# Layer-1 polymax attention: computing the polynomial from SBUF operands only, and releasing the score banks to TensorE after ScalarE's reads

A Trainium2 kernel in raw Bass, reviewed for correctness before it was run.

## The reference

~~~python
import numpy as np
import jax
import jax.numpy as jnp
def _softmax(x, axis=-1):
    return jax.nn.softmax(x, axis=axis)
def _gelu(x):
    return jax.nn.gelu(x, approximate=True)
def _silu(x):
    return jax.nn.silu(x)
def _sigmoid(x):
    return jax.nn.sigmoid(x)
def _layernorm(x, axis=-1, eps=1e-05):
    m = jnp.mean(x, axis=axis, keepdims=True)
    v = jnp.var(x, axis=axis, keepdims=True)
    return (x - m) / jnp.sqrt(v + eps)
def _scatter_add(tgt, idx, src, axis=0):
    return tgt.at[idx].add(src)
def _segment_sum(src, seg, n):
    return jax.ops.segment_sum(src, seg, n)
kernel_name = 'mk_vit_tower_d2_tok_img1024_r4_3082a7'
def setup_inputs(seed: int=0):
    np.random.seed(seed)
    _w = jnp.asarray
    def _rec_inputs():
        import jax
        import jax.numpy as jnp
        _rk = jax.random.key(seed)
        x = -0.00016672 + 0.999947 * jax.random.normal(jax.random.fold_in(_rk, 1), (64, 3, 128, 128), jnp.float32)
        return x
    x = _rec_inputs()
    def _L0_tok_setup():
        import jax, jax.numpy as jnp
        import numpy as np
        B, C, H, W_IMG = (64, 3, 96, 96)
        P = 16
        EMBED = 256
        PATCH_DIM = C * P * P
        key = jax.random.key(seed)
        k1, k2 = jax.random.split(key)
        x = jax.random.normal(k1, (B, C, H, W_IMG), dtype=jnp.float32)
        W = jax.random.normal(k2, (PATCH_DIM, EMBED), dtype=jnp.float32) * (1.0 / np.sqrt(PATCH_DIM))
        b = jnp.zeros((EMBED,), dtype=jnp.float32)
        return {'x': x, 'W': W, 'b': b}
    _L0_tok_all = _L0_tok_setup()
    _L0_tok_in = {k: v for k, v in _L0_tok_all.items() if k in ('W', 'b')}
    del _L0_tok_all
    def _L0_attn_setup():
        import jax, jax.numpy as jnp
        import numpy as np
        B, L, E, H = (4, 256, 256, 16)
        D = E // H
        SPARSITY = 0.4
        NEG_INF = jnp.float32(-1e+30)
        key = jax.random.key(seed)
        ks = jax.random.split(key, 8)
        s = 0.02
        return {'hidden_states': jax.random.normal(ks[0], (B, L, E), jnp.float32), 'qkv_w': jax.random.normal(ks[1], (3 * E, E), jnp.float32) * s, 'qkv_b': jax.random.normal(ks[2], (3 * E,), jnp.float32) * s, 'r_w1': jax.random.normal(ks[3], (E // 4, E), jnp.float32) * s, 'r_b1': jax.random.normal(ks[4], (E // 4,), jnp.float32) * s, 'r_w2': jax.random.normal(ks[5], (H, E // 4), jnp.float32) * s, 'r_b2': jax.random.normal(ks[6], (H,), jnp.float32) * s}
    _L0_attn_all = _L0_attn_setup()
    _L0_attn_in = {k: v for k, v in _L0_attn_all.items() if k in ('qkv_w', 'qkv_b', 'r_w1', 'r_b1', 'r_w2', 'r_b2')}
    del _L0_attn_all
    def _L0_ffn_setup():
        import jax, jax.numpy as jnp
        import numpy as np
        E = 8
        G = 4
        LG = 2
        TOPK = 2
        ROUTE_SCALE = 1.0
        def _grouped_mm(x, w, counts):
            counts = counts.astype(jnp.int32)
            if hasattr(jax.lax, 'ragged_dot'):
                return jax.lax.ragged_dot(x, w, counts)
            offs = jnp.cumsum(counts)
            eid = jnp.searchsorted(offs, jnp.arange(x.shape[0]), side='right')
            oh = jax.nn.one_hot(eid, w.shape[0], dtype=x.dtype)
            return jnp.einsum('nd,ne,edh->nh', x, oh, w)
        key = jax.random.key(seed)
        ks = jax.random.split(key, 8)
        bs, slen, dim, hid, shid = (2, 512, 256, 128, 256)
        std = 0.02
        return {'x': jax.random.normal(ks[0], (bs, slen, dim), jnp.float32), 'w_gate': jax.random.normal(ks[1], (E, dim), jnp.float32) * std, 'w1': jax.random.normal(ks[2], (E, dim, hid), jnp.float32) * std, 'w2': jax.random.normal(ks[3], (E, hid, dim), jnp.float32) * std, 'w3': jax.random.normal(ks[4], (E, dim, hid), jnp.float32) * std, 'sw1': jax.random.normal(ks[5], (shid, dim), jnp.float32) * std, 'sw2': jax.random.normal(ks[6], (dim, shid), jnp.float32) * std, 'sw3': jax.random.normal(ks[7], (shid, dim), jnp.float32) * std, 'expert_bias': jnp.zeros((E,), jnp.float32)}
    _L0_ffn_all = _L0_ffn_setup()
    _L0_ffn_in = {k: v for k, v in _L0_ffn_all.items() if k in ('w_gate', 'w1', 'w2', 'w3', 'sw1', 'sw2', 'sw3', 'expert_bias')}
    del _L0_ffn_all
    def _L1_attn_setup():
        import math
        import jax, jax.numpy as jnp
        import numpy as np
        N_HEAD = 16
        X_INT = -100.0
        Y_INT = 1.0
        POWER = 2
        DIVISOR = 1000.0
        def polymax(x):
            m = Y_INT / X_INT
            lin_cond = (x >= X_INT) & (x <= 0)
            x_lin = jnp.where(lin_cond, x, 0.0)
            lin = jnp.where(lin_cond, m * x_lin + Y_INT, 0.0)
            pos_cond = x > 0
            x_pos = jnp.where(pos_cond, x, 0.0)
            poly = jnp.where(pos_cond, x_pos ** POWER + Y_INT, 0.0)
            return (poly + lin) / DIVISOR
        key = jax.random.key(seed)
        k1, k2, k3 = jax.random.split(key, 3)
        B, T, C = (2, 512, 256)
        x = jax.random.normal(k1, (B, T, C), dtype=jnp.float32)
        W_attn = jax.random.normal(k2, (C, 3 * C), dtype=jnp.float32) * (1.0 / math.sqrt(C))
        W_proj = jax.random.normal(k3, (C, C), dtype=jnp.float32) * (1.0 / math.sqrt(C))
        return {'x': x, 'W_attn': W_attn, 'W_proj': W_proj}
    _L1_attn_all = _L1_attn_setup()
    _L1_attn_in = {k: v for k, v in _L1_attn_all.items() if k in ('W_attn', 'W_proj')}
    del _L1_attn_all
    def _L1_ffn_setup():
        import jax, jax.numpy as jnp
        import numpy as np
        EPS = 1e-08
        def _ternary_linear(x, w):
            alpha = jnp.mean(jnp.abs(w))
            w_t = jnp.sign(w) * (jnp.abs(w) > 0.5 * alpha).astype(w.dtype)
            w_q = w + jax.lax.stop_gradient(w_t - w)
            d = x.shape[-1]
            rms = jnp.sqrt(jnp.sum(x * x, axis=-1, keepdims=True)) / jnp.sqrt(jnp.asarray(d, x.dtype))
            x_norm = x / (rms + EPS)
            return jnp.einsum('bsd,fd->bsf', x_norm, w_q)
        key = jax.random.key(seed)
        k1, k2, k3 = jax.random.split(key, 3)
        d_model, d_ff = (256, 1024)
        B, S = (4, 1024)
        x = jax.random.normal(k1, (B, S, d_model), dtype=jnp.float32)
        w_up = jax.random.normal(k2, (d_ff, d_model), dtype=jnp.float32) * 0.02
        w_down = jax.random.normal(k3, (d_model, d_ff), dtype=jnp.float32) * 0.02
        return {'x': x, 'w_up': w_up, 'w_down': w_down}
    _L1_ffn_all = _L1_ffn_setup()
    _L1_ffn_in = {k: v for k, v in _L1_ffn_all.items() if k in ('w_up', 'w_down')}
    del _L1_ffn_all
    return {'x': x, 'L0_tok_W': _L0_tok_in['W'], 'L0_tok_b': _L0_tok_in['b'], 'L0_attn_qkv_w': _L0_attn_in['qkv_w'], 'L0_attn_qkv_b': _L0_attn_in['qkv_b'], 'L0_attn_r_w1': _L0_attn_in['r_w1'], 'L0_attn_r_b1': _L0_attn_in['r_b1'], 'L0_attn_r_w2': _L0_attn_in['r_w2'], 'L0_attn_r_b2': _L0_attn_in['r_b2'], 'L0_ffn_w_gate': _L0_ffn_in['w_gate'], 'L0_ffn_w1': _L0_ffn_in['w1'], 'L0_ffn_w2': _L0_ffn_in['w2'], 'L0_ffn_w3': _L0_ffn_in['w3'], 'L0_ffn_sw1': _L0_ffn_in['sw1'], 'L0_ffn_sw2': _L0_ffn_in['sw2'], 'L0_ffn_sw3': _L0_ffn_in['sw3'], 'L0_ffn_expert_bias': _L0_ffn_in['expert_bias'], 'L1_attn_W_attn': _L1_attn_in['W_attn'], 'L1_attn_W_proj': _L1_attn_in['W_proj'], 'L1_ffn_w_up': _L1_ffn_in['w_up'], 'L1_ffn_w_down': _L1_ffn_in['w_down']}
def reference(x, L0_tok_W, L0_tok_b, L0_attn_qkv_w, L0_attn_qkv_b, L0_attn_r_w1, L0_attn_r_b1, L0_attn_r_w2, L0_attn_r_b2, L0_ffn_w_gate, L0_ffn_w1, L0_ffn_w2, L0_ffn_w3, L0_ffn_sw1, L0_ffn_sw2, L0_ffn_sw3, L0_ffn_expert_bias, L1_attn_W_attn, L1_attn_W_proj, L1_ffn_w_up, L1_ffn_w_down):
    import jax
    import jax.numpy as jnp
    def _L0_tok_ref(x, W, b):
        import jax, jax.numpy as jnp
        import numpy as np
        B, C, H, W_IMG = (64, 3, 96, 96)
        P = 16
        EMBED = 256
        PATCH_DIM = C * P * P
        Bn, Cn, Hn, Wn = x.shape
        gh, gw = (Hn // P, Wn // P)
        patches = x.reshape(Bn, Cn, gh, P, gw, P)
        patches = patches.transpose(0, 2, 4, 1, 3, 5)
        patches = patches.reshape(Bn, gh * gw, Cn * P * P)
        return jnp.einsum('bnd,de->bne', patches, W) + b
    def _L0_attn_ref(hidden_states, qkv_w, qkv_b, r_w1, r_b1, r_w2, r_b2):
        import jax, jax.numpy as jnp
        import numpy as np
        B, L, E, H = (4, 256, 256, 16)
        D = E // H
        SPARSITY = 0.4
        NEG_INF = jnp.float32(-1e+30)
        bsz, tgt_len, embed_dim = hidden_states.shape
        qkv = (hidden_states @ qkv_w.T + qkv_b).reshape(bsz, tgt_len, 3, H, D)
        qkv = jnp.transpose(qkv, (2, 0, 3, 1, 4))
        q, k, v = (qkv[0], qkv[1], qkv[2])
        h1 = jax.nn.relu(hidden_states @ r_w1.T + r_b1)
        routing_logits = jax.nn.sigmoid(h1 @ r_w2.T + r_b2)
        routing_scores = jax.nn.sigmoid(routing_logits)
        attn = jnp.einsum('bhqd,bhkd->bhqk', q, k) / jnp.sqrt(jnp.float32(D))
        k_keep = max(1, int(tgt_len * SPARSITY))
        rs_t = jnp.transpose(routing_scores, (0, 2, 1))
        _, top_idx = jax.lax.top_k(rs_t, k_keep)
        keep = jnp.zeros((bsz, H, tgt_len), dtype=bool)
        keep = keep.at[jnp.arange(bsz)[:, None, None], jnp.arange(H)[None, :, None], top_idx].set(True)
        sparse = jnp.where(keep[:, :, None, :], attn, NEG_INF)
        w = jax.nn.softmax(sparse.astype(jnp.float32), axis=-1).astype(q.dtype)
        out = jnp.einsum('bhqk,bhkd->bhqd', w, v)
        out = jnp.transpose(out, (0, 2, 1, 3)).reshape(bsz, tgt_len, embed_dim)
        return out
    def _L0_ffn_ref(x, w_gate, w1, w2, w3, sw1, sw2, sw3, expert_bias):
        import jax, jax.numpy as jnp
        import numpy as np
        E = 8
        G = 4
        LG = 2
        TOPK = 2
        ROUTE_SCALE = 1.0
        def _grouped_mm(x, w, counts):
            counts = counts.astype(jnp.int32)
            if hasattr(jax.lax, 'ragged_dot'):
                return jax.lax.ragged_dot(x, w, counts)
            offs = jnp.cumsum(counts)
            eid = jnp.searchsorted(offs, jnp.arange(x.shape[0]), side='right')
            oh = jax.nn.one_hot(eid, w.shape[0], dtype=x.dtype)
            return jnp.einsum('nd,ne,edh->nh', x, oh, w)
        bs, slen, dim = x.shape
        xf = x.reshape(-1, dim)
        N = xf.shape[0]
        logits = xf @ w_gate.T
        scores = jax.nn.softmax(logits.astype(jnp.float32), axis=-1)
        original = scores
        s = (scores + expert_bias).reshape(N, G, E // G)
        group_scores = jax.lax.top_k(s, 2)[0].sum(-1)
        top_groups = jax.lax.top_k(group_scores, LG)[1]
        keep = jnp.zeros((N, G), bool).at[jnp.arange(N)[:, None], top_groups].set(True)
        masked = jnp.where(keep[:, :, None], s, -jnp.inf).reshape(N, E)
        topk_idx = jax.lax.top_k(masked, TOPK)[1]
        weights = (jnp.take_along_axis(original, topk_idx, axis=1) * ROUTE_SCALE).astype(x.dtype)
        counts = jnp.bincount(topk_idx.reshape(-1), length=E)
        flat_idx = topk_idx.reshape(-1)
        routed_in = xf[flat_idx]
        routed_in = (routed_in.astype(jnp.float32) * weights.reshape(-1, 1)).astype(x.dtype)
        h = jax.nn.silu(_grouped_mm(routed_in, w1, counts)) * _grouped_mm(routed_in, w3, counts)
        routed_out = _grouped_mm(h, w2, counts)
        shared = jax.nn.silu(xf @ sw1.T) * (xf @ sw3.T) @ sw2.T
        out = shared.at[flat_idx].add(routed_out)
        return out.reshape(bs, slen, dim)
    def _L1_attn_ref(x, W_attn, W_proj):
        import math
        import jax, jax.numpy as jnp
        import numpy as np
        N_HEAD = 16
        X_INT = -100.0
        Y_INT = 1.0
        POWER = 2
        DIVISOR = 1000.0
        def polymax(x):
            m = Y_INT / X_INT
            lin_cond = (x >= X_INT) & (x <= 0)
            x_lin = jnp.where(lin_cond, x, 0.0)
            lin = jnp.where(lin_cond, m * x_lin + Y_INT, 0.0)
            pos_cond = x > 0
            x_pos = jnp.where(pos_cond, x, 0.0)
            poly = jnp.where(pos_cond, x_pos ** POWER + Y_INT, 0.0)
            return (poly + lin) / DIVISOR
        B, T, C = x.shape
        H = N_HEAD
        hd = C // H
        qkv = x @ W_attn
        q, k, v = jnp.split(qkv, 3, axis=-1)
        q = q.reshape(B, T, H, hd).transpose(0, 2, 1, 3)
        k = k.reshape(B, T, H, hd).transpose(0, 2, 1, 3)
        v = v.reshape(B, T, H, hd).transpose(0, 2, 1, 3)
        att = jnp.einsum('bhid,bhjd->bhij', q, k) * (1.0 / math.sqrt(hd))
        causal = jnp.tril(jnp.ones((T, T), dtype=bool))
        att = jnp.where(causal[None, None], att, -jnp.inf)
        att = polymax(att)
        y = jnp.einsum('bhij,bhjd->bhid', att, v)
        y = y.transpose(0, 2, 1, 3).reshape(B, T, C)
        return y @ W_proj
    def _L1_ffn_ref(x, w_up, w_down):
        import jax, jax.numpy as jnp
        import numpy as np
        EPS = 1e-08
        def _ternary_linear(x, w):
            alpha = jnp.mean(jnp.abs(w))
            w_t = jnp.sign(w) * (jnp.abs(w) > 0.5 * alpha).astype(w.dtype)
            w_q = w + jax.lax.stop_gradient(w_t - w)
            d = x.shape[-1]
            rms = jnp.sqrt(jnp.sum(x * x, axis=-1, keepdims=True)) / jnp.sqrt(jnp.asarray(d, x.dtype))
            x_norm = x / (rms + EPS)
            return jnp.einsum('bsd,fd->bsf', x_norm, w_q)
        h = jax.nn.gelu(_ternary_linear(x, w_up), approximate=False)
        return _ternary_linear(h, w_down)
    h = _L0_tok_ref(x, L0_tok_W, L0_tok_b)
    h = h + _L0_attn_ref(_layernorm(h, axis=-1), L0_attn_qkv_w, L0_attn_qkv_b, L0_attn_r_w1, L0_attn_r_b1, L0_attn_r_w2, L0_attn_r_b2)
    h = h + _L0_ffn_ref(_layernorm(h, axis=-1), L0_ffn_w_gate, L0_ffn_w1, L0_ffn_w2, L0_ffn_w3, L0_ffn_sw1, L0_ffn_sw2, L0_ffn_sw3, L0_ffn_expert_bias)
    h = h + _L1_attn_ref(_layernorm(h, axis=-1), L1_attn_W_attn, L1_attn_W_proj)
    h = h + _L1_ffn_ref(_layernorm(h, axis=-1), L1_ffn_w_up, L1_ffn_w_down)
    return h
_drawn_inputs = setup_inputs
def setup_inputs(seed=0):
    import zlib
    import numpy as np
    out = dict(_drawn_inputs(seed))
    spreads = {'L0_tok_b': (0.0, 0.1), 'L0_ffn_expert_bias': (0.0, 0.696)}
    factors = {'L0_attn_qkv_b': 2.693,
     'L0_attn_r_b1': 4.347,
     'L0_ffn_w_gate': 8.0,
     'L0_ffn_w1': 5.468,
     'L0_ffn_w2': 5.026,
     'L0_ffn_w3': 4.73,
     'L0_ffn_sw1': 3.636,
     'L0_ffn_sw2': 3.607,
     'L0_ffn_sw3': 3.601,
     'L1_attn_W_attn': 4.519,
     'L1_attn_W_proj': 4.489}
    for name, (base, spread) in spreads.items():
        noise = np.random.default_rng([zlib.crc32(name.encode()), seed]).standard_normal(out[name].shape)
        drawn = base * np.exp(spread * noise) if base else spread * noise
        out[name] = jnp.asarray(drawn.astype(out[name].dtype))
    for name, factor in factors.items():
        out[name] = (out[name] * factor).astype(out[name].dtype)
    return out
~~~

## The kernel before

This version passed the check below.

Parts that the change does not touch are left out, as marked.

~~~python
from contextlib import ExitStack
import numpy as np
import concourse.bass as bass
from concourse import mybir
ALU = mybir.AluOpType
ACT = mybir.ActivationFunctionType
AX = mybir.AxisListType
F32 = mybir.dt.float32
BF16 = mybir.dt.bfloat16
F16 = mybir.dt.float16
P = 128
SLOTS = 8
IMGS = 8
L = 64
TILES = 4
TOK = IMGS * L
E = 256
C = E // P
NH = 16
HD = E // NH
HP = NH // 2
KEEP = int(L * 0.4)
KP = 6
NX = 8
HID = 128
FF = 1024
NF = FF // P
NEG = -1e30
EPS = 1e-5
VW = HD + 1
BIG = 3e38
WS = 1024.0
HS = 32.0
SETUP_V = 9 + IMGS + 4
TOP = 2 * (KEEP // 8) + 4
TAKEN = -4.0
def build(nc, x, tokW, tokb, wqkv, bqk, bv, rW1, rb1, rW2, rb2, gateW, eb, w1, w3, w2, s1, s3, s2,
          wat, wpr, wup, wdn, ident, par, sel, delta, rev64, cmask, ridx, iota64, rev8, out):
    with ExitStack() as ctx:
        def sb(name, shape, dt=F32):
            return ctx.enter_context(nc.sbuf_tensor(name, shape, dt))
        def sem(name):
            return ctx.enter_context(nc.semaphore(name))
        PS = ctx.enter_context(nc.psum_tensor("PS", [P, 8, 512], F32))
        PF = PS[:, :, :].rearrange("p b n -> p (b n)")
# ... lines 46 to 67 left out
        H = sb("H", [P, SLOTS * TILES, E])
# ... lines 69 to 96 left out
        NT = SLOTS * TILES
        CH = 2 * NT
        RB = CH // 4
# ... lines 100 to 110 left out
        AC = [sb("AT", [P, 64]), sb("CT", [P, 64])]
# ... lines 112 to 120 left out
        PH = PS[:, 0:2, :].rearrange("p b n -> p (b n)").bitcast(F16)
        racc = sb("racc", [64, HID]); gm = sb("gm", [64, HID]); gT = sb("gT", [P, 64])
        UP_BANKS = (4, 6, 7, 5)
# ... lines 124 to 150 left out
        F = Pm
        relu_s = (th, hs)
        lin = (u, late)
        diag = PT[:, 0, 0:2, :].rearrange("p k n -> p (k n)")
        diag_out = PT[:, 1, :, :].rearrange("p (t k) n -> p t (k n)", t=TILES)
# ... lines 156 to 170 left out
        cnt_mm, cnt_ok, dn_mm, embed_mm, embed_out, f0_ok = sems("cnt_mm cnt_ok dn_mm embed_mm embed_out f0_ok")
        f2_ok, g_ok, gate_mm, gex_ok, gh_out, gl_ok = sems("f2_ok g_ok gate_mm gex_ok gh_out gl_ok")
        gl_out, gm_ok, gT_mm, gT_ok, h1_mm, h1_out, h2_ok = sems("gl_out gm_ok gT_mm gT_ok h1_mm h1_out h2_ok")
        h3_ok, h4_ok, h5_ok, high_w, hs_ok, hs_split, k_mm = sems("h3_ok h4_ok h5_ok high_w hs_ok hs_split k_mm")
        k_out, keep_ok, lg_ok, lin_ok, loaded_A, loaded_B = sems("k_out keep_ok lg_ok lin_ok loaded_A loaded_B")
        loaded_embed, loaded_experts, loaded_wat, low_w = sems("loaded_embed loaded_experts loaded_wat low_w")
        mb_ok, msq_ok, oh_ok, oh_prev_ok, ohT_mm, ohT_ok = sems("mb_ok msq_ok oh_ok oh_prev_ok ohT_mm ohT_ok")
# ... lines 178 to 212 left out
        LAST = SLOTS - 1
# ... lines 214 to 242 left out
        def _(pe):
            PASSES = ((0, 0), (1, 0), (0, 1))
# ... lines 245 to 302 left out
            def image_values(j):
# ... lines 304 to 310 left out
                m.then_inc(v_mm, 1)
            def image_scores(t, left, right, hb):
                for b in range(2):
                    for c in range(C):
                        for i in range(4):
                            at, r = t * P + b * L, slice(32 * i, 32 * i + 32)
                            m = pe.matmul(PS[b * L:(b + 1) * L, i, hb + c * P:hb + (c + 1) * P],
                                          left[r, c, at:at + L], right[r, c, :, at:at + L],
                                          start=False, stop=True, tile_position=(32 * i, b * L),
                                          skip_group_check=True)
                return m
            def scores(g, pair):
# ... lines 323 to 328 left out
                for t in (2 * pair, 2 * pair + 1):
                    hb = (t % 2) * 256
                    for i in range(4):
                        pe.matmul(PS[:, i, hb:hb + 256], selb[:, t, :], mb[:, 4 * i:4 * i + 4, :],
                                  start=True, stop=False, skip_group_check=True)
                    image_scores(t, qT, kM, hb).then_inc(s_mm, 1)
            def weights_T(g, t, half):
                if half == 0:
# ... lines 337 to 356 left out
                values(g, 0, 0)
                weights_T(g, 1, 0)
                values(g, 0, 1)
                weights_T(g, 1, 1)
                if nxt:
                    pe.wait_ge(pt_out, 2 * (TILES * g + 1) + 1)
                    embed(g + 1, (0,))
                values(g, 1, 0)
                values(g, 1, 1)
                if nxt:
                    embed(g + 1, (1, 2, 3))
                    pe.wait_ge(embed_out, 2 * g + 3)
            def attend_second(g, turn):
                weights_T(g, 2, 0)
                if not isinstance(g, int):
                    pe.wait_ge(embed_out, 2 * g + 4)
                weights_T(g, 2, 1)
                values(g, 2, 0)
                weights_T(g, 3, 0)
                values(g, 2, 1)
                weights_T(g, 3, 1)
                pe.wait_ge(pt_out, 2 * (TILES * g + 3) + 1)
                turn(0)
                values(g, 3, 0)
                values(g, 3, 1)
                turn(1)
            def turn2(g, last):
                if last:
                    pe.wait_ge(Bq_out, 2)
                else:
                    pe.wait_ge(q_out, 2 * g + 4)
                transpose_in(g, xn2, 6, xn2_ok, xT2_mm)
            def A4(g, last):
                if last:
                    pe.wait_ge(Bk_out, 4)
                else:
                    pe.wait_ge(rt1, g + 2)
                pe.wait_ge(xT2_v, 2 * g + 1)
                if last:
                    pe.wait_ge(x8_ok, 2)
                two_T([(5, s1_h, 0, a_mm), (6, s3_h, 0, b_mm)], (x4_hi, x4_lo), xT2_a, xT2_v, g)
                if not last:
                    pe.wait_ge(h1_out, g + 2)
                for t in range(TILES):
                    m = rows_product(PS[:, 4, t * NX:(t + 1) * NX], (x4_hi, x4_lo), slice(t * P, (t + 1) * P),
                                     gateW_h, slice(0, NX), C)
                m.then_inc(gate_mm, 1)
                proj_T(7, s1_h, P, (x4_hi, x4_lo), a_mm)
                pe.wait_ge(lg_ok, g + 1)
                proj_T(4, s3_h, P, (x4_hi, x4_lo), b_mm)
                if not last:
                    scores(g + 1, 0)
                pe.wait_ge(hs_split, 4 * g + 4)
                for t in range(TILES):
                    rows_product(PS[:, 5 + t // 2, (t % 2) * E:(t % 2 + 1) * E], (hs_hi, hs_lo),
                                 slice(t * P, (t + 1) * P), s2_h, slice(0, E), C).then_inc(sh_mm, 1)
            pe.wait_ge(loaded_embed, 16 * len(loads_embed))
            pe.wait_ge(low_w, 1)
            embed(0)
            pe.wait_ge(loaded_A, 16 * len(loads_A))
            pe.wait_ge(setup_v, SETUP_V)
            transpose_in(0, xn1, 4, xn1_ok, xT1_mm)
            pe.wait_ge(low_w, 7)
            A2(0)
            scores(0, 0)
            with pe.Fori(0, LAST) as i:
                scores(i, 1)
                pe.wait_ge(h3_ok, 2 * i + 1)
                attend_first(i, True)
                attend_second(i, lambda c: transpose_chunk(i + 1, c, xn1, 4 + c, xn1_ok, xT1_mm))
                A2(i + 1, lambda: turn2(i, False))
                A4(i, False)
            def routed_tables():
                pe.wait_ge(loaded_experts, 16 * len(loads_experts))
                pe.wait_ge(x8_ok, 2)
                for n, w in enumerate((w1_s, w3_s)):
                    for e in range(NX):
                        for c in range(C):
                            m = pe.matmul(PS[:, 4 + 2 * n, e * NX:(e + 1) * NX], w[:, e, c, :], x8[:, c, :],
                                          start=(c == 0), stop=(c == C - 1))
                    m.then_inc(tab_mm, 1)
                for n in range(2):
                    pe.wait_ge(tabT_ok, n + 1)
                    pe.transpose(PS[0:64, 4 + 2 * n, 0:P], AC[n][:, :], ident_s[:, :]).then_inc(tab_t, 1)
            def routed_count():
                pe.wait_ge(Bv_out, 2)
                pe.wait_ge(cnt_ok, 1)
                pe.matmul(PS[:, 7, 0:NX], ones[:, :], cnt[:, :], start=True, stop=True).then_inc(cnt_mm, 1)
            def routed_sums(g):
                i = g - 1
                pe.wait_ge(f2_ok, TILES * g + TILES)
                pe.wait_ge(silu_hi_ok, i + 1)
                pe.wait_ge(silu_lo_ok, i + 1)
                pe.wait_ge(oh_prev_ok, i + 1)
                for k in range(RB):
                    for part in (silu_hi, silu_lo):
                        m = pe.matmul(PS[0:64, 2, 0:HID], one_hot_prev[:, k, :], part[:, k, :],
                                      start=(k == 0 and part is silu_hi), stop=(k == RB - 1 and part is silu_lo))
                m.then_inc(acc_mm, 1)
            def routed_turn(g):
                i = g - 1
                count = in_reg(pe, i + 1)
                pe.wait_ge(setup_v, 1)
                pe.wait_ge(oh_ok, count)
                for k in range(RB):
                    m = pe.transpose(PH[0:64, k * P:(k + 1) * P], one_hot[:, k, :], identh[:, :])
                m.then_inc(ohT_mm, 1)
            def routed_gates(g):
                i = g - 1
                pe.wait_ge(racc_ok, i + 2)
                pe.wait_ge(ohT_ok, i + 1)
                for k in range(RB):
                    for part in range(2):
                        m = pe.matmul(PS[:, (2, 3, 0, 1)[k // 4], (k % 4) * P:(k % 4 + 1) * P],
                                      one_hot_T[:, k * P:(k + 1) * P], tabA[:, part, :],
                                      start=(part == 0), stop=(part == 1))
                    if k == RB // 2 - 1 or k == RB - 1:
                        m.then_inc(z_mm, 1)
            def routed_out():
                pe.wait_ge(gm_ok, 1)
                pe.transpose(PS[:, 0, 0:64], gm[:, :], ident_s[0:64, 0:64]).then_inc(gT_mm, 1)
                pe.wait_ge(gT_ok, 1)
                for e in range(NX):
                    m = pe.matmul(PS[0:NX, 1, 0:E], gT[:, e * NX:(e + 1) * NX], w2_s[:, e, :],
                                  start=(e == 0), stop=(e == NX - 1))
                m.then_inc(r8_mm, 1)
            def B1_qk(g, before):
                pe.wait_ge(x3T_a, 2 * g + 2)
                pe.wait_ge(x3T_v, 2 * g + 2)
                for c in range(C):
                    proj_T(4 + c, wat_h, E + c * P, (x1_hi, x1_lo), Bk_mm)
                for c in range(C):
                    if before:
                        pe.wait_ge(h5_ok, TILES * (g - 2) + 2 * c + 2)
                    elif not first(g) and c == 1:
                        pe.wait_ge(h4_ok, 1)
                    proj_T(6 + c, wat_h, c * P, (x1_hi, x1_lo), Bq_mm)
            def B1_v(g, tiles):
                halves_ = (x1_hi, x1_lo)
                for t in tiles:
                    if t == 0:
                        pe.wait_ge(Bq_out, 2 * g + 2)
                    for j in (2 * t, 2 * t + 1):
                        for n, ((wi, xi), c) in enumerate((pa, c) for pa in PASSES for c in range(C)):
                            wv = wat_h[:, wi, c, 2 * E:3 * E].rearrange("p (h e d) -> p e h d", e=2, d=HD)
                            for e in range(2):
                                m = pe.matmul(PS[e * L:(e + 1) * L, (7, 5)[t // 2], (j % 4) * P:(j % 4 + 1) * P],
                                              halves_[xi][:, c, j * L:(j + 1) * L], wv[:, e, :, :],
                                              start=(n == 0), stop=(n == 3 * C - 1))
                    m.then_inc(Bv_mm, 1)
            def B2_scores(g, t):
                if t == 0:
                    pe.wait_ge(Bk_out, 4 * g + 4)
                    pe.wait_ge(Bq_out, 2 * g + 2)
                elif t == 2:
                    pe.wait_ge(f2_ok, TILES * g + 2)
                hb = (t % 2) * 256
                for i in range(4):
                    pe.matmul(PS[:, i, hb:hb + 256], identb[:, :], cmaskb[:, :, :], start=True, stop=False,
                              skip_group_check=True)
                for b in range(2):
                    for c in range(C):
                        for i in range(4):
                            at, r = t * P + b * L, slice(32 * i, 32 * i + 32)
                            m = pe.matmul(PS[:, i, hb + c * P + b * L:hb + c * P + (b + 1) * L],
                                          kB[r, c, 2 * t + b, :, :], qT[r, c, at:at + L],
                                          start=False, stop=True, tile_position=(32 * i, 0), skip_group_check=True)
                m.then_inc(Bs_mm, 1)
            def B2_values(g, pair, bank):
                for t in (2 * pair, 2 * pair + 1):
                    pe.wait_ge(f2_ok, TILES * g + t + 1)
                    for c in range(C):
                        for b in range(2):
                            for i in range(4):
                                at = i * E + c * P + b * L
                                to = c * E + (t % 2) * P + b * L
                                m = pe.matmul(PS[32 * i:32 * i + 32, bank, to:to + L], V2[:, t, b, 2 * i + c, :, :],
                                              F[:, t % 2, at:at + L], start=True, stop=True,
                                              tile_position=(0, 32 * i))
                    m.then_inc(Y_mm, 1)
            def B2_proj(g, pair, bank):
                pe.wait_ge(yT_out, 2 * g + pair + 1)
                for t in (2 * pair, 2 * pair + 1):
                    for c in range(C):
                        m = pe.matmul(PS[:, bank, (t % 2) * E:(t % 2 + 1) * E], xT2[:, c, t * P:(t + 1) * P],
                                      wpr_s[:, c, :], start=(c == 0), stop=(c == C - 1))
                m.then_inc(pr_mm, 1)
            def B3_up(g, nxt):
                pe.wait_ge(x4T_a, 2 * g + 2)
                pe.wait_ge(x4T_v, 2 * g + 2)
                for f in range(NF):
                    if f == 3 and nxt:
                        pe.wait_ge(Bv_out, 4 * g + 8)
                    if f >= 4:
                        pe.wait_ge(g_ok, NF * g + f - 3)
                    for k, (part, c) in enumerate((part, c) for part in (x4_hi, x4_lo) for c in range(C)):
                        m = pe.matmul(PS[:, UP_BANKS[f % 4], :], wup_h[:, c, f * P:(f + 1) * P], part[:, c, :],
                                      start=(k == 0), stop=(k == 2 * C - 1))
                    m.then_inc(up_mm, 1)
            def gram(f, t, start, stop):
                return pe.matmul(PS[:, 6 + t // 2, (t % 2) * E:(t % 2 + 1) * E], G_hi[:, f, t * P:(t + 1) * P],
                                 G_both[:, f, :, t * P:(t + 1) * P], start=start, stop=stop, skip_group_check=True)
            def B3_squares(g):
                pe.wait_ge(gl_out, NF * g + NF)
                for t in range(TILES):
                    for f in range(NF):
                        m = gram(f, t, f == 0, f == NF - 1)
                    if t % 2:
                        m.then_inc(ss_mm, 1)
            def B3_down(g):
                for t in range(TILES):
                    if t == 2:
                        pe.wait_ge(h4_ok, 2 * (g + 1) + 1)
                    for k, (part, f) in enumerate((part, f) for part in (G_hi, G_lo) for f in range(NF)):
                        m = pe.matmul(PS[:, 6 + t // 2, (t % 2) * E:(t % 2 + 1) * E],
                                      part[:, f, t * P:(t + 1) * P], wdn_h[:, f, :],
                                      start=(k == 0), stop=(k == 2 * NF - 1))
                    m.then_inc(dn_mm, 1)
            def B3_down_last(g):
                for f in range(NF):
                    pe.wait_ge(gl_out, NF * g + f + 1)
                    if f == NF - 1:
                        for t in range(TILES):
                            for k in range(NF):
                                m = gram(k, t, k == 0, k == NF - 1)
                            if t % 2:
                                m.then_inc(ss_mm, 1)
                    for t in range(TILES):
                        for part in (G_hi, G_lo):
                            m = pe.matmul(PS[:, t, 0:E], part[:, f, t * P:(t + 1) * P], wdn_h[:, f, :],
                                          start=(f == 0 and part is G_hi), stop=(f == NF - 1 and part is G_lo))
                        if f == NF - 1:
                            m.then_inc(dn_mm, 1)
            def slot_B(g, prev, nxt, routed=None):
                B2_scores(g, 2)
                if not prev:
                    routed_count()
                B2_scores(g, 3)
                if prev:
                    pe.wait_ge(g_ok, NF * g)
                else:
                    pe.wait_ge(Bv_out, 4 * g + 4)
                    pe.wait_ge(tab_ok, 2)
                    pe.wait_ge(tab_lo_ok, 1)
                    pe.wait_ge(racc_ok, 1)
                B2_values(g, 0, 5)
# ... lines 603 to 670 left out
        def _(act):
# ... lines 672 to 767 left out
            def relus(g, t):
                hb = (t % 2) * 256
                act.wait_ge(Bs_mm, TILES * g + 2 * (t // 2) + 2)
                act.activation(relu_s[t % 2][:, :], PS[:, 0:4, hb:hb + 256], ACT.Relu).then_inc(relu_ok, 1)
            def lins(g, t):
                hb = (t % 2) * 256
                act.activation(lin[t % 2][:, :], PS[:, 0:4, hb:hb + 256], ACT.Relu, scale=-0.01).then_inc(lin_ok, 1)
            def quads(g, t):
                act.wait_ge(relu_ok, TILES * g + t + 1)
                v = relu_s[t % 2][:, :]
                act.activation(v, v, ACT.Square).then_inc(quad_ok, 1)
            def a_B3(g, nxt):
# ... lines 780 to 915 left out
        def _(dve):
# ... lines 917 to 1041 left out
            def soft(g, t):
                hb = (t % 2) * 256
                dve.wait_ge(s_mm, TILES * g + 2 * (t // 2) + 2)
                dve.tensor_reduce(mx[:, t % 2, :].rearrange("p (i h) -> p i h", i=4),
                                  PS[:, 0:4, hb:hb + 256].rearrange("p i (h k) -> p i h k", k=L), AX.X, ALU.max)\
                   .then_inc(smax, 1)
                dve.wait_ge(smax, TILES * g + t + 1)
                if not (first(g) and t < 2):
                    dve.wait_ge(pt_mm, 2 * (TILES * g + t - 1))
                dve.tensor_tensor(Pm[:, t % 2, :].rearrange("p (i h k) -> p i h k", i=4, k=L),
                                  PS[:, 0:4, hb:hb + 256].rearrange("p i (h k) -> p i h k", k=L),
                                  mx[:, t % 2, :].rearrange("p (i h) -> p i h", i=4).unsqueeze(3)
                                  .broadcast_to([P, 4, 4, L]), ALU.subtract).then_inc(p_sub, 1)
# ... lines 1055 to 1149 left out
            def expert_choice(between):
# ... lines 1151 to 1165 left out
                for a in range(4):
                    for b in range(a + 1, 4):
                        dve.tensor_tensor(cmp[:, :], gs[:, :, a], gs[:, :, b], ALU.is_ge).then_inc(routed_step, 1)
                        dve.wait_ge(routed_step, after("routed"))
                        dve.tensor_tensor(wins[:, :, a], wins[:, :, a], cmp[:, :], ALU.add).then_inc(routed_step, 1)
                        dve.wait_ge(routed_step, after("routed"))
                        dve.tensor_tensor(wins[:, :, b], wins[:, :, b], cmp[:, :], ALU.subtract).then_inc(routed_step, 1)
                        dve.wait_ge(routed_step, after("routed"))
                dve.tensor_scalar(gk[:, :, :], wins[:, :, :], 2.0, None, ALU.is_ge).then_inc(routed_step, 1)
                dve.wait_ge(routed_step, after("routed"))
                dve.tensor_scalar(gd[:, :, :], gk[:, :, :], -1.0, BIG, ALU.add, ALU.mult).then_inc(routed_step, 1)
# ... lines 1177 to 1197 left out
                        dve.wait_ge(routed_step, after("routed"))
                    cols = slice(k * NT, (k + 1) * NT)
                    dve.tensor_scalar(ei[:, cols], rsm[ck][:, :], -1.0, float(NX), ALU.mult, ALU.add)\
                       .then_inc(routed_step, 1)
                    dve.wait_ge(routed_step, after("routed"))
                    dve.tensor_tensor(r3["a"], r3[oh], r3["pr"], ALU.mult).then_inc(routed_step, 1)
                    dve.wait_ge(routed_step, after("routed"))
                    dve.tensor_reduce(wt[:, cols], r3["a"], AX.X, ALU.add).then_inc(routed_step, 1)
                    dve.wait_ge(routed_step, after("routed"))
                    if k == 0:
                        between()
                dve.tensor_tensor(rs["a"][:, :], rs["oh1"][:, :], rs["oh2"][:, :], ALU.add).then_inc(routed_step, 1)
                dve.wait_ge(routed_step, after("routed"))
                dve.tensor_reduce(cnt[:, :], rs["a"][:, :].rearrange("p (t e) -> p e t", e=NX), AX.X, ALU.add)\
                   .then_inc(cnt_ok, 1)
            def row_codes():
                dve.wait_ge(cnt_mm, 1)
                dve.tensor_copy(off[:, :], PS[:, 7, 0:NX]).then_inc(routed_step, 1)
                dve.wait_ge(routed_step, after("routed"))
                for e in range(1, NX):
                    dve.tensor_tensor(off[:, e:e + 1], off[:, e:e + 1], off[:, e - 1:e], ALU.add).then_inc(routed_step, 1)
                    dve.wait_ge(routed_step, after("routed"))
                dve.tensor_scalar(gg[:, :], ridx_s[:, :], off[:, 0:1], None, ALU.is_ge).then_inc(routed_step, 1)
                dve.wait_ge(routed_step, after("routed"))
                for e in range(1, NX - 1):
                    dve.scalar_tensor_tensor(out=gg[:, :], in0=ridx_s[:, :], scalar=off[:, e:e + 1],
                                             in1=gg[:, :], op0=ALU.is_ge, op1=ALU.add).then_inc(routed_step, 1)
                    dve.wait_ge(routed_step, after("routed"))
                dve.scalar_tensor_tensor(out=code[:, 0:CH], in0=gg[:, :], scalar=float(NX), in1=ei[:, :],
                                         op0=ALU.mult, op1=ALU.add).then_inc(routed_step, 1)
                dve.wait_ge(routed_step, after("routed"))
                dve.memset(code[:, CH:CH + RB], 0.0).then_inc(routed_zero, 1)
                dve.wait_ge(routed_zero, 4)
                dve.memset(racc[:, :], 0.0).then_inc(racc_ok, 1)
                dve.memset(cmp[:, 0:1], 0.0).then_inc(silu_hi_ok, 1)
                dve.memset(cmp[:, 1:2], 0.0).then_inc(oh_prev_ok, 1)
            def one_hots(g):
                if not first(g):
                    dve.wait_ge(oh_prev_ok, g + 1)
                dve.tensor_tensor(one_hot, iota_s[:, :].unsqueeze(1).broadcast_to([P, RB, 64]),
                                  code[:, bass.ds(RB * g, RB)].unsqueeze(2).broadcast_to([P, RB, 64]),
                                  ALU.is_equal).then_inc(oh_ok, 1)
            def sums_in(g):
                dve.wait_ge(acc_mm, g)
                dve.wait_ge(racc_ok, g)
                dve.tensor_tensor(racc[:, :], racc[:, :], PS[0:64, 2, 0:HID], ALU.add).then_inc(racc_ok, 1)
            def weighted(k, g):
                return wt[:, bass.ds(RB * (g - 1) + k * RB // 2, RB // 2)].unsqueeze(2)\
                    .broadcast_to([P, RB // 2, HID])
            def half_batch(k):
                return wz[:, k * RB * HID // 2:(k + 1) * RB * HID // 2].rearrange("p (k n) -> p k n", n=HID)
            def gates_in(g):
                for k in range(2):
                    dve.wait_ge(z_mm, 2 * g - 1 + k)
                    z = PS[:, 2 - 2 * k:4 - 2 * k, :].rearrange("p b (k n) -> p (b k) n", n=HID)
                    dve.tensor_tensor(half_batch(k), z, weighted(k, g), ALU.mult).then_inc(wz_ok, 1)
            def silus(g):
                for k in range(2):
                    cols = slice(k * RB * HID // 2, (k + 1) * RB * HID // 2)
                    dve.wait_ge(tz_ok, 2 * g - 1 + k)
                    dve.scalar_tensor_tensor(out=wz[:, cols], in0=tz[:, cols], scalar=1.0, in1=wz[:, cols],
                                             op0=ALU.add, op1=ALU.mult).then_inc(silu_step, 1)
            def weighted_silus(g):
                for k in range(2):
                    dve.wait_ge(silu_step, 2 * g - 1 + k)
                    dve.tensor_tensor(half_batch(k), half_batch(k), weighted(k, g), ALU.mult).then_inc(silu_ok, 1)
            def gated_sums():
                dve.wait_ge(racc_ok, LAST - 1)
                dve.scalar_tensor_tensor(out=gm[:, :], in0=racc[:, :], scalar=0.5, in1=tabC[:, :], op0=ALU.mult,
                                         op1=ALU.mult).then_inc(gm_ok, 1)
            def routed_rows_in():
                dve.wait_ge(r8_mm, 1)
                dve.tensor_tensor(H[0:NX, TILES * LAST, :], H[0:NX, TILES * LAST, :], PS[0:NX, 1, 0:E], ALU.add)\
                   .then_inc(r8_ok, 1)
                dve.wait_ge(r8_ok, 1)
            def norm3(g):
                dve.wait_ge(rstd3_ok, g + 1)
                normalize(g, xn1, mv, rstd, xn3_ok)
            def v_B1(g):
                for c in range(C):
                    dve.wait_ge(Bk_mm, 2 * g + c + 1)
                    for e in range(2):
                        dve.tensor_scalar(kB[:, c, :, e, :], PS[:, 4 + c, :].rearrange("p (j q) -> p j q", q=L),
                                          par_s[:, 2 + e:3 + e], None, ALU.mult).then_inc(Bk_out, 1)
            def v_x3T(g):
                for c in range(C):
                    dve.wait_ge(x3T_a, 2 * g + c + 1)
                    dve.tensor_tensor(x1_lo[:, c, 0:TOK], PS[:, 4 + c, :], x1_hi[:, c, 0:TOK], ALU.subtract)\
                       .then_inc(x3T_v, 1)
            def poly(g, t):
                hb = (t % 2) * 256
                dve.wait_ge(lin_ok, TILES * g + 2 * (t // 2) + 2)
                dve.wait_ge(quad_ok, TILES * g + t + 1)
                dve.scalar_tensor_tensor(out=lin[t % 2][:, :], in0=lin[t % 2][:, :], scalar=1.0,
                                         in1=relu_s[t % 2][:, :], op0=ALU.add,
                                         op1=ALU.add).then_inc(f0_ok, 1)
                dve.wait_ge(f0_ok, TILES * g + t + 1)
                if not (first(g) and t < 2):
                    dve.wait_ge(Y_mm, TILES * g + t - 1)
                Fv = F[:, t % 2, :].rearrange("p (i n) -> p i n", i=4)
                dve.scalar_tensor_tensor(out=Fv, in0=PS[:, 0:4, hb:hb + 256], scalar=-100.0,
                                         in1=lin[t % 2][:, :].rearrange("p (i n) -> p i n", i=4), op0=ALU.is_ge,
                                         op1=ALU.mult).then_inc(f2_ok, 1)
            def turned(g, pair, bank):
                dve.wait_ge(Y_mm, TILES * g + 2 * pair + 2)
                dve.tensor_scalar(xT2[:, :, pair * 2 * P:(pair + 1) * 2 * P],
                                  PS[:, bank, :].rearrange("p (c n) -> p c n", c=C), 1e-3, None, ALU.mult)\
                   .then_inc(yT_out, 1)
            def projected(g, pair, bank):
                dve.wait_ge(pr_mm, 2 * g + pair + 1)
                rows2 = H[:, bass.ds(TILES * g + 2 * pair, 2), :]
                dve.tensor_tensor(rows2, rows2, PS[:, bank, :].rearrange("p (t n) -> p t n", t=2), ALU.add)\
                   .then_inc(h4_ok, 1)
            def norm4(g, pair):
                tiles = range(2 * pair, 2 * pair + 2)
                ts = slice(2 * pair, 2 * pair + 2)
                count = in_reg(dve, 2 * g + pair + 1)
                dve.wait_ge(setup_v, 1)
                dve.wait_ge(h4_ok, count)
                stats(g, st2, mv2, vr[:, 0, :], ve4_st, ve4_mv, ve4_ok, tiles)
                dve.tensor_copy(vr[:, 1, ts], mv2[:, ts, 1]).then_inc(ve4_ok, 1)
                dve.wait_ge(rstd4_ok, 2 * g + pair + 1)
                n = 8 * g + 4 * pair
                dve.tensor_tensor(rr[:, ts], rq[:, 1, ts], rq[:, 0, ts], ALU.mult).then_inc(r4_step, 1)
                dve.wait_ge(r4_step, n + 1)
                dve.tensor_scalar(rr[:, ts], rr[:, ts], 1e-8, None, ALU.add).then_inc(r4_step, 1)
                dve.wait_ge(r4_step, n + 2)
                dve.reciprocal(rr[:, ts], rr[:, ts]).then_inc(r4_step, 1)
                dve.wait_ge(r4_step, n + 3)
                dve.tensor_tensor(r4[:, ts], rr[:, ts], rq[:, 0, ts], ALU.mult).then_inc(r4_step, 1)
                dve.wait_ge(r4_step, n + 4)
                normalize(g, xn2, mv2, r4, xn4_ok, tiles)
            def v_x4T(g):
                for c in range(C):
                    dve.wait_ge(x4T_a, 2 * g + c + 1)
                    dve.tensor_tensor(x4_lo[:, c, :], PS[:, 6 + c, :], x4_hi[:, c, :], ALU.subtract)\
                       .then_inc(x4T_v, 1)
            def g_parts(g, f0, f1):
                for f in range(f0, f1):
                    dve.wait_ge(gh_out, NF * g + f + 1)
                    dve.tensor_tensor(G_lo[:, f, :], g32[f], G_hi[:, f, :], ALU.subtract)\
                       .then_inc(gl_out, 1)
            def mean_squares(g):
                dve.wait_ge(diag_ok, 2)
                for t in range(TILES):
                    dve.wait_ge(ss_mm, 2 * g + t // 2 + 1)
                    dve.tensor_tensor_reduce(diag_out[:, t, :], PS[:, 6 + t // 2, (t % 2) * E:(t % 2 + 1) * E], diag,
                                             1.0 / FF, 0.0, ALU.mult, ALU.add, msq[:, t:t + 1]).then_inc(msq_ok, 1)
            def one_over_rms(g):
                dve.wait_ge(rg_ok, g + 1)
                dve.tensor_scalar(rge[:, :], rg[:, :], 1e-8, None, ALU.add).then_inc(rg_step, 1)
                dve.wait_ge(rg_step, 2 * g + 1)
                dve.reciprocal(rgi[:, :], rge[:, :]).then_inc(rg_step, 1)
            def ffn_out(g, last=False):
                dve.wait_ge(rg_step, 2 * g + 2)
                for t in range(TILES):
                    dve.wait_ge(dn_mm, TILES * g + 2 * (t // 2) + 2)
                    at = TILES * g + t
                    rows = PS[:, t, 0:E] if last else PS[:, 6 + t // 2, (t % 2) * E:(t % 2 + 1) * E]
                    dve.scalar_tensor_tensor(out=H[:, at, :], in0=rows, scalar=rgi[:, t:t + 1], in1=H[:, at, :],
                                             op0=ALU.mult, op1=ALU.add).then_inc(h5_ok, 1)
            def stats3(g):
                stats(g, st, mv, ve, ve3_st, ve3_mv, ve3_ok)
            def slot_B(g, prev, nxt, routed=None):
                if nxt:
                    stats3(g + 1)
                    norm3(g + 1)
                turned(g, 0, 5)
                if prev:
                    mean_squares(g - 1)
                if nxt:
                    v_x3T(g + 1)
                poly(g, 2)
                projected(g, 0, 7)
                if prev:
                    one_over_rms(g - 1)
                poly(g, 3)
                if not prev:
                    v_B1(g + 1)
                norm4(g, 0)
                if prev:
                    ffn_out(g - 1)
                if routed:
                    sums_in(g)
                if routed == "last":
                    gated_sums()
                if nxt and prev:
                    v_B1(g + 1)
                if routed == "batch":
                    gates_in(g)
                    silus(g)
                elif routed:
                    routed_rows_in()
# ... lines 1391 to 1441 left out
def _layout(inputs):
# ... lines 1443 to 1473 left out
    maps = dict(
        x=x, tokW=chunks(a["L0_tok_W"]), tokb=rows(a["L0_tok_b"]), wqkv=chunks(qkv), bqk=bqk, bv=rows(qb[2 * E:]),
        rW1=chunks(a["L0_attn_r_w1"].T), rb1=a["L0_attn_r_b1"][:, None], rW2=a["L0_attn_r_w2"].T,
        rb2=np.tile(a["L0_attn_r_b2"], IMGS)[:, None], gateW=chunks(a["L0_ffn_w_gate"].T),
# ... lines 1478 to 1484 left out
def kernel(**inputs):
# ... lines 1486 to 1489 left out
    args = {n: nc.dram_tensor("in_" + n, v.shape, F32, kind="ExternalInput").ap() for n, v in arrays.items()}
    out = nc.dram_tensor("out_0", (SLOTS, P, TILES, E), F32, kind="ExternalOutput").ap()
# ... lines 1492 to 1496 left out
~~~

## The change

The change takes VectorE's polymax step off PSUM. The cut at -100 is no longer tested on the raw scores; it is tested on the linear part `relu(-0.01*s)`, which is at most 1 exactly when the score is at least -100. The sum `lin + 1 + relu²` goes into the `relu_s` buffer so that `lin` survives for that test. With ScalarE now the only reader of the layer-1 scores in banks 0-3, TensorE waits on `lin_ok` rather than `f2_ok` before it writes the next scores or the routed sums, and `poly` needs only its own tile's `lin`.

~~~diff
--- before.py
+++ after.py
@@ -443,9 +443,9 @@
                 pe.wait_ge(cnt_ok, 1)
                 pe.matmul(PS[:, 7, 0:NX], ones[:, :], cnt[:, :], start=True, stop=True).then_inc(cnt_mm, 1)
             def routed_sums(g):
                 i = g - 1
-                pe.wait_ge(f2_ok, TILES * g + TILES)
+                pe.wait_ge(lin_ok, TILES * g + TILES)
                 pe.wait_ge(silu_hi_ok, i + 1)
                 pe.wait_ge(silu_lo_ok, i + 1)
                 pe.wait_ge(oh_prev_ok, i + 1)
                 for k in range(RB):
@@ -508,9 +508,9 @@
                 if t == 0:
                     pe.wait_ge(Bk_out, 4 * g + 4)
                     pe.wait_ge(Bq_out, 2 * g + 2)
                 elif t == 2:
-                    pe.wait_ge(f2_ok, TILES * g + 2)
+                    pe.wait_ge(lin_ok, TILES * g + 2)
                 hb = (t % 2) * 256
                 for i in range(4):
                     pe.matmul(PS[:, i, hb:hb + 256], identb[:, :], cmaskb[:, :, :], start=True, stop=False,
                               skip_group_check=True)
@@ -1284,21 +1284,18 @@
                     dve.wait_ge(x3T_a, 2 * g + c + 1)
                     dve.tensor_tensor(x1_lo[:, c, 0:TOK], PS[:, 4 + c, :], x1_hi[:, c, 0:TOK], ALU.subtract)\
                        .then_inc(x3T_v, 1)
             def poly(g, t):
-                hb = (t % 2) * 256
-                dve.wait_ge(lin_ok, TILES * g + 2 * (t // 2) + 2)
+                dve.wait_ge(lin_ok, TILES * g + t + 1)
                 dve.wait_ge(quad_ok, TILES * g + t + 1)
-                dve.scalar_tensor_tensor(out=lin[t % 2][:, :], in0=lin[t % 2][:, :], scalar=1.0,
+                dve.scalar_tensor_tensor(out=relu_s[t % 2][:, :], in0=lin[t % 2][:, :], scalar=1.0,
                                          in1=relu_s[t % 2][:, :], op0=ALU.add,
                                          op1=ALU.add).then_inc(f0_ok, 1)
                 dve.wait_ge(f0_ok, TILES * g + t + 1)
                 if not (first(g) and t < 2):
                     dve.wait_ge(Y_mm, TILES * g + t - 1)
-                Fv = F[:, t % 2, :].rearrange("p (i n) -> p i n", i=4)
-                dve.scalar_tensor_tensor(out=Fv, in0=PS[:, 0:4, hb:hb + 256], scalar=-100.0,
-                                         in1=lin[t % 2][:, :].rearrange("p (i n) -> p i n", i=4), op0=ALU.is_ge,
-                                         op1=ALU.mult).then_inc(f2_ok, 1)
+                dve.scalar_tensor_tensor(out=F[:, t % 2, :], in0=lin[t % 2][:, :], scalar=1.0,
+                                         in1=relu_s[t % 2][:, :], op0=ALU.is_le, op1=ALU.mult).then_inc(f2_ok, 1)
             def turned(g, pair, bank):
                 dve.wait_ge(Y_mm, TILES * g + 2 * pair + 2)
                 dve.tensor_scalar(xT2[:, :, pair * 2 * P:(pair + 1) * 2 * P],
                                   PS[:, bank, :].rearrange("p (c n) -> p c n", c=C), 1e-3, None, ALU.mult)\
~~~

## The check

The check is the build for the chip, then a run in the instruction-level simulator with its race detector on. The run must end, and the outputs must be finite and agree with the reference within bounds. The ways it can end:

A. it passes
B. a data race: two accesses to the same memory (SBUF, PSUM or DRAM) that nothing orders, a PSUM bank conflict among them
C. a semaphore race: a wait that different increments can meet, or an increment or clear that is not ordered with a wait and can change what the wait sees
D. deadlock or hang: instructions wait on each other for ever, whether the build finds the cycle, the simulator stops, or the run times out
E. NaN or inf turns up in an output or on the way
F. wrong values: finite, but they differ from the reference by more than the check allows
G. a read of memory that was never written or still holds another tile's data, or an access out of bounds
H. the build refuses the kernel: no space, an operand or instruction that the hardware rules do not allow, or a check of the builder such as low-precision accumulation
I. the chip stops the program with an error

## The review, before the run

**Numerics.** For s ≥ 0, `lin` is 0, so the test passes and the result is s² + 1. For -100 ≤ s < 0, `lin` lies in (0, 1] and the result is 1 - 0.01·s. Below -100 the factor is 0. A causal-masked score near -1e30 gives `lin` near 1e28, which is finite, so 0 · 1e28 = 0. Rounding of 0.01 matters only for scores within an ulp or so of -100, where the jump is 2 against squares in the hundreds. Safe.

**Shapes and operands.** `lin[t % 2][:, :]` and `relu_s[t % 2][:, :]` were already paired in the first instruction. `F[:, t % 2, :]` was split by `i=4` before, so it has the same 1024 elements. Writing `relu_s` in place is elementwise. Safe.

**VectorE read after write.** The second instruction reads the `relu_s` that the first wrote, and `dve.wait_ge(f0_ok, TILES * g + t + 1)` stands between them. Safe.

**F reuse.** `Y_mm >= TILES*g + t - 1` still guards the write of F, and `B2_values` still waits for `f2_ok`. Safe.

**PSUM banks 0-3.** VectorE no longer reads the scores. `lins` has no wait of its own, so it must follow `relus` on ScalarE. `lin_ok >= 4g+2` therefore follows all ScalarE reads of tiles 0 and 1, and `4g+4` those of tiles 2 and 3. `B2_scores(g, 2)` and `routed_sums` may then write. Safe on the PSUM side.

**The `lin_ok` count in `poly`.** There is one increment per tile in order, so `4g+t+1` names this tile. Safe.

**SBUF buffers `relu_s` and `lin`: the least trusted place.** Each has two slots, picked by `t % 2`, so `relus(g, 2)` overwrites what `relus(g, 0)` filled, and `lins(g, 2)` does the same for `lin[0]`. The only wait in `relus` is `act.wait_ge(Bs_mm, TILES * g + 2 * (t // 2) + 2)`; `lins` has none.

Before the change that wait was sufficient by a chain. `Bs_mm = 4g+4` came after `B2_scores(g, 2)`, which waited for `f2_ok >= 4g+2`. So `poly(g, 0)` and `poly(g, 1)` had finished with both buffers.

Now `B2_scores(g, 2)` waits only for `lin_ok >= 4g+2`, which ScalarE raises itself. The chain is ScalarE `lin_ok`, TensorE scores 2 and 3, `Bs_mm`, ScalarE `relus(g, 2)`. VectorE is not in it.

The new `poly` also holds the buffers longer. `relu_s[0]` is written by the first instruction and read by the second, and `lin[0]` is read by both. `poly(g, 0)` may be between its two instructions when ScalarE writes the next relu and linear values there. No ScalarE wait on `f0_ok` or `f2_ok` is visible.

**What could still order it.** If ScalarE computes the next slot's `rstd3` before `relus(g, 2)`, its wait on `ve3_ok` would follow `poly(g, 1)` in VectorE order, because `stats3(g + 1)` opens VectorE's slot. That covers only slots with `nxt`; the last slot has no `stats3`. Slot 0 may be covered by `cnt_ok` in `routed_count`, which stands before `B2_scores(g, 3)`. ScalarE's slot order is not shown, so these paths cannot be confirmed.

**Tiles 0 and 1 of the next slot.** `B2_values` for the second pair waits for `f2_ok` up to `4g+4`. If TensorE issues it before the next slot's scores, as the bank use suggests, those overwrites remain ordered.

**Deadlock.** The new waits are met earlier than the old ones and add no cycle.

The likely first failure is a write-after-read or write-after-write race between ScalarE's `relus`/`lins` for tiles 2 and 3 and VectorE's `poly` for tiles 0 and 1.

Chances: A 0.28, B 0.63, C 0.02, D 0.01, E 0.01, F 0.03, G 0.01, H 0.01, I 0.00

Forecast: B

## The result

The version failed with a data race.

~~~text
RaceCondition: Single-core race (core 0)
WRITE(th) without proper synchronization with prior op READ(th) which is DVE instruction #880, but this WRITE is only synchronized with DVE instructions through #877.
Prior Instruction I-5364 : DVE TensorScalarPtr wait:S[Y_mm]>=3 out=[dt.float32@Pm_set:[[2048, 128], [1, 1024]]] in=[dt.float32@u_set:[[1024, 128], [1, 1024]], 1, dt.float32@th_set:[[1024, 128], [1, 1024]]] op0=AluOpType.is_le reverse0=False op1=AluOpType.mult reverse1=False apply_transpose=False is_tensor_scalar_addr=False is_scalar_tensor_tensor=True is_tensor_tensor_scan=False negate_second_output=False  update:S[f2_ok]++1
Current Instruction I-4077 : ACT Activation wait:S[Bs_mm]>=R[Activation_tmp_4074] out=[dt.float32@th_set:[[1024, 128], [1, 1024]]] in=[dt.float32@PS_set:[[4096, 128], [512, 4], [1, 256]], 0, 1, 0] func=ActivationFunctionType.Relu  update:S[relu_ok]++1
~~~

## The repair

A later version passed the same check. Against the failing version:

~~~diff
--- before.py
+++ after.py
@@ -761,18 +761,20 @@
             def a_B1_v(g, half):
                 act.wait_ge(Bv_mm, TILES * g + 2 * half + 2)
                 for e in range(2):
                     r = slice(e * L, (e + 1) * L)
                     act.activation(V2[r, 2 * half:2 * half + 2, :, :, e, :].rearrange("p t b h d -> p (t b) h d"),
                                    PS[r, (7, 5)[half], :].rearrange("p (j h d) -> p j h d", j=4, d=HD),
                                    ACT.Copy, scale=1 / WS).then_inc(Bv_out, 1)
             def relus(g, t):
                 hb = (t % 2) * 256
+                if not (first(g) and t < 2):
+                    act.wait_ge(f2_ok, TILES * g + t - 1)
                 act.wait_ge(Bs_mm, TILES * g + 2 * (t // 2) + 2)
                 act.activation(relu_s[t % 2][:, :], PS[:, 0:4, hb:hb + 256], ACT.Relu).then_inc(relu_ok, 1)
             def lins(g, t):
                 hb = (t % 2) * 256
                 act.activation(lin[t % 2][:, :], PS[:, 0:4, hb:hb + 256], ACT.Relu, scale=-0.01).then_inc(lin_ok, 1)
             def quads(g, t):
                 act.wait_ge(relu_ok, TILES * g + t + 1)
                 v = relu_s[t % 2][:, :]
                 act.activation(v, v, ACT.Square).then_inc(quad_ok, 1)
~~~

## Why

**The fault.** `relu_s = (th, hs)` and `lin = (u, late)` each have two slots, picked by `t % 2`. ScalarE fills them in `relus`, `quads` and `lins`, and VectorE reads them in `poly`. No line shown guards ScalarE's return to a slot two tiles later directly. In `relus` the only wait was `act.wait_ge(Bs_mm, TILES * g + 2 * (t // 2) + 2)`, a wait on TensorE, and `lins` has none.

The guard used to come through TensorE. `B2_scores(g, 2)` held `pe.wait_ge(f2_ok, TILES * g + 2)`, and `f2_ok` is raised by the last instruction of `poly`. When `Bs_mm` reached 4g+4, `poly(g, 0)` and `poly(g, 1)` had therefore finished with both slots. The old line protected the PSUM banks and, by this chain, also the SBUF buffers.

The change replaced it with `pe.wait_ge(lin_ok, TILES * g + 2)`. For the PSUM banks that is right, since VectorE no longer reads the scores in them. But `lin_ok` is raised by ScalarE, so the chain now runs ScalarE, TensorE, ScalarE and leaves VectorE out.

**The message, counted out.** The prior instruction has `is_le`, `mult`, inputs `u` and `th`, output `Pm`: the second instruction of `poly` for an even tile. Its wait is `Y_mm>=3`, and `TILES * g + t - 1` = 3 with even t gives g = 1, t = 0.

The current instruction is a `relus` that writes `th`, so its tile is even too. `relus(1, 0)` must precede the read, because `poly` waits for `quad_ok` and `quads` waits for `relu_ok`. The next writer of `th` among the `relus` calls is `relus(1, 2)`. Its wait on `Bs_mm` comes to 8.

- Before the change, `Bs_mm` = 8 followed `f2_ok` ≥ 6, that is, after `poly(1, 1)`.
- After the change, it follows `lin_ok` ≥ 6, which says nothing of `poly(1, 0)`. The checker finds the write ordered after VectorE instruction 877 only, while the read is 880.

The rewrite of `poly` also makes its second instruction read `relu_s`. Earlier only the first one did. This lengthens the hold on `th`, but the missing order comes from the wait in `B2_scores`.

**The repair.** The whole of it is `act.wait_ge(f2_ok, TILES * g + t - 1)` in `relus`, with a condition that skips the first two tiles, which no earlier `poly` precedes. Tile (g, t) is increment 4g+t+1 of `f2_ok`, so the value 4g+t-1 names the `poly` two tiles back, the last `poly` to use the same slot. For `relus(1, 2)` it is 5, which is `poly(1, 0)`. At a slot change, `relus(g + 1, 0)` waits for 4g+3, which is `poly(g, 2)`.

`f2_ok` is on the second instruction of `poly`, which itself waited for the first through `f0_ok`, so both are done. `lins(g, t)` has no wait and reads the same scores as `relus(g, t)`. If it follows that call on ScalarE, the one wait covers `lin` as well.

This is a cure: the writer now waits for the reader's completion. No line of the repair is unrelated. TensorE keeps its earlier release through `lin_ok`, and the repaired version passed.

**Not settled.** The register's value in the current instruction is not printed, so `relus(1, 2)` is an inference. The message does not name instruction 877. A race of `lins` on `u` is to be expected from the same gap but was not reported. The new wait in `routed_sums` does not appear in the message.

## On a chip

It could do harm on a chip: the engines run in parallel, and the Trainium skill's "Trainium Architecture — The Big Picture" calls unsynchronised access to the same memory by two engines a real hazard. If ScalarE's write landed between the two instructions of `poly`, the second would multiply its mask by the raw relu of a later tile, and finite wrong values would go into `F`. Whether the timing would ever let that happen is not shown.

## The review in hindsight

The forecast was right. The deciding step was to rebuild the old chain: "`Bs_mm = 4g+4` came after `B2_scores(g, 2)`, which waited for `f2_ok >= 4g+2`", then to follow the new one and find that "VectorE is not in it". It named the pair that the tool's report counts out to, `relus(g, 2)` against `poly(g, 0)`.

Two smaller points were off. "The new `poly` also holds the buffers longer" is true of `relu_s` only; the old `poly` already touched `lin` in both of its instructions. The possible cover through `ve3_ok`, and the suggestion that the last slot was the exposed one, did not bear out: the reported read counts out to slot 1. The review did mark those paths as unconfirmed.

## What to carry to other kernels

When a wait is moved to an earlier semaphore because one buffer no longer needs the later one, list every other buffer that the old wait ordered through a chain of engines. Here the wait on `f2_ok` guarded PSUM banks openly and two SBUF double buffers silently. For each buffer that is used again, find the last reader's increment and a path from it to the next writer; where that reader is on another engine, a semaphore raised by the writer itself supplies no such path unless the writer had already waited for that reader before raising it. The plain cure is a wait in the writer on the reader's count, one lap of the slots back.
